# Routing-weight delivery to token slots through fp16 matmuls, and filler matmuls that keep the tensor engine busy during routing

A Trainium2 kernel in raw Bass, reviewed for correctness before it was run.

## The reference

~~~python
import numpy as np
import jax
import jax.numpy as jnp
def _softmax(x, axis=-1):
    return jax.nn.softmax(x, axis=axis)
def _gelu(x):
    return jax.nn.gelu(x, approximate=True)
def _silu(x):
    return jax.nn.silu(x)
def _sigmoid(x):
    return jax.nn.sigmoid(x)
def _layernorm(x, axis=-1, eps=1e-05):
    m = jnp.mean(x, axis=axis, keepdims=True)
    v = jnp.var(x, axis=axis, keepdims=True)
    return (x - m) / jnp.sqrt(v + eps)
def _scatter_add(tgt, idx, src, axis=0):
    return tgt.at[idx].add(src)
def _segment_sum(src, seg, n):
    return jax.ops.segment_sum(src, seg, n)
kernel_name = 'mk_xattn_ffn_d1_seqx_r4_37f202'
def setup_inputs(seed: int=0):
    np.random.seed(seed)
    _w = jnp.asarray
    def _rec_inputs():
        import jax
        import jax.numpy as jnp
        _rk = jax.random.key(seed)
        x = -0.0003929 + 0.9999 * jax.random.normal(jax.random.fold_in(_rk, 1), (8, 112, 256), jnp.float32)
        _lenS = 112 - jax.random.randint(jax.random.fold_in(_rk, 7), (8,), 0, max(1, 112 // 4) + 1, jnp.int32)
        _lenS2 = 375 - jax.random.randint(jax.random.fold_in(_rk, 8), (8,), 0, max(1, 375 // 4) + 1, jnp.int32)
        _ctx_1024P = jax.random.normal(jax.random.fold_in(_rk, 11), (8, 16, 256), jnp.float32)
        _ctx_1024c = jax.random.dirichlet(jax.random.fold_in(_rk, 511), 0.3 * jnp.ones((16,), jnp.float32), (8, 375))
        _ctx_1024t = jnp.einsum('bsk,bkd->bsd', _ctx_1024c, _ctx_1024P)
        _ctx_1024t = _ctx_1024t * jax.lax.rsqrt(jnp.mean(jnp.square(_ctx_1024t)) + 1e-12) * 0.953939
        ctx_1024 = 4.13588e-05 + 0.999923 * (_ctx_1024t + 0.3 * jax.random.normal(jax.random.fold_in(_rk, 611), (8, 375, 256), jnp.float32))
        return (x, ctx_1024)
    x, ctx_1024 = _rec_inputs()
    def _L0_xattn_setup():
        import jax, jax.numpy as jnp
        import numpy as np
        key = jax.random.key(seed)
        k1, k2 = jax.random.split(key)
        B, L, V, D = (8, 512, 256, 256)
        hidden_states = jax.random.normal(k1, (B, L, D), dtype=jnp.float32)
        visual_hidden_state = jax.random.normal(k2, (B, V, D), dtype=jnp.float32)
        return {'hidden_states': hidden_states, 'visual_hidden_state': visual_hidden_state}
    _L0_xattn_all = _L0_xattn_setup()
    _L0_xattn_in = {k: v for k, v in _L0_xattn_all.items() if k in ()}
    del _L0_xattn_all
    def _L0_ffn_setup():
        import jax, jax.numpy as jnp
        import numpy as np
        NUM_EXPERTS = 8
        N_EMBD = 256
        D_FF = 4 * N_EMBD
        B, S = (4, 512)
        key = jax.random.key(seed)
        ks = jax.random.split(key, 6)
        x = jax.random.normal(ks[0], (B, S, N_EMBD), dtype=jnp.float32)
        gate_w = jax.random.normal(ks[1], (N_EMBD, NUM_EXPERTS), dtype=jnp.float32) * 0.02
        w1 = jax.random.normal(ks[2], (NUM_EXPERTS, N_EMBD, D_FF), dtype=jnp.float32) * 0.02
        b1 = jnp.zeros((NUM_EXPERTS, D_FF), dtype=jnp.float32)
        w2 = jax.random.normal(ks[3], (NUM_EXPERTS, D_FF, N_EMBD), dtype=jnp.float32) * 0.02
        b2 = jnp.zeros((NUM_EXPERTS, N_EMBD), dtype=jnp.float32)
        return {'x': x, 'gate_w': gate_w, 'w1': w1, 'b1': b1, 'w2': w2, 'b2': b2}
    _L0_ffn_all = _L0_ffn_setup()
    _L0_ffn_in = {k: v for k, v in _L0_ffn_all.items() if k in ('gate_w', 'w1', 'b1', 'w2', 'b2')}
    del _L0_ffn_all
    return {'x': x, 'ctx_1024': ctx_1024, 'L0_ffn_gate_w': _L0_ffn_in['gate_w'], 'L0_ffn_w1': _L0_ffn_in['w1'], 'L0_ffn_b1': _L0_ffn_in['b1'], 'L0_ffn_w2': _L0_ffn_in['w2'], 'L0_ffn_b2': _L0_ffn_in['b2']}
def reference(x, ctx_1024, L0_ffn_gate_w, L0_ffn_w1, L0_ffn_b1, L0_ffn_w2, L0_ffn_b2):
    import jax
    import jax.numpy as jnp
    def _L0_xattn_ref(hidden_states, visual_hidden_state):
        import jax, jax.numpy as jnp
        import numpy as np
        scores = jnp.einsum('bld,bvd->blv', hidden_states, visual_hidden_state)
        probs = jax.nn.softmax(scores, axis=-1)
        return jnp.einsum('blv,bvd->bld', probs, visual_hidden_state)
    def _L0_ffn_ref(x, gate_w, w1, b1, w2, b2):
        import jax, jax.numpy as jnp
        import numpy as np
        NUM_EXPERTS = 8
        N_EMBD = 256
        D_FF = 4 * N_EMBD
        B, S = (4, 512)
        Bb, Ss, D = x.shape
        x_flat = x.reshape(-1, D)
        router_logits = x_flat @ gate_w
        router_probs = jax.nn.softmax(router_logits, axis=-1)
        expert_idx = jnp.argmax(router_probs, axis=-1)
        expert_w = jnp.take_along_axis(router_probs, expert_idx[:, None], axis=1)[:, 0]
        out = jnp.zeros_like(x_flat)
        for e in range(NUM_EXPERTS):
            h = jax.nn.gelu(x_flat @ w1[e] + b1[e], approximate=False)
            y = h @ w2[e] + b2[e]
            sel = expert_idx == e
            out = out + jnp.where(sel, expert_w, 0.0)[:, None] * y
        return out.reshape(Bb, Ss, D)
    x = x + _L0_xattn_ref(_layernorm(x, axis=-1), ctx_1024)
    x = x + _L0_ffn_ref(_layernorm(x, axis=-1), L0_ffn_gate_w, L0_ffn_w1, L0_ffn_b1, L0_ffn_w2, L0_ffn_b2)
    return x
_drawn_inputs = setup_inputs
def setup_inputs(seed=0):
    import zlib
    import numpy as np
    out = dict(_drawn_inputs(seed))
    spreads = {'L0_ffn_b1': (0.0, 0.8), 'L0_ffn_b2': (0.0, 0.678)}
    factors = {'L0_ffn_gate_w': 3.27, 'L0_ffn_w1': 4.435, 'L0_ffn_w2': 4.143}
    for name, (base, spread) in spreads.items():
        noise = np.random.default_rng([zlib.crc32(name.encode()), seed]).standard_normal(out[name].shape)
        drawn = base * np.exp(spread * noise) if base else spread * noise
        out[name] = jnp.asarray(drawn.astype(out[name].dtype))
    for name, factor in factors.items():
        out[name] = (out[name] * factor).astype(out[name].dtype)
    return out
~~~

## The kernel before

This version passed the check below.

~~~python
from contextlib import ExitStack
import concourse.bass as bass
from concourse import mybir
F32 = mybir.dt.float32
F16 = mybir.dt.float16
I32 = mybir.dt.int32
ALU = mybir.AluOpType
ACT = mybir.ActivationFunctionType
AX = mybir.AxisListType.X
P = 128
EPS = 1e-5
SPLIT = 3
def xattn_moe(nc, x, ctx_in, gate_w, w1, b1, w2, b2, out):
    B, L, D = x.shape
    V = ctx_in.shape[1]
    NE, _, F = w1.shape
    DC, FC = D // P, F // P
    VP = V // SPLIT
    T = B * L
    NT = (T + NE * (P - 1)) // P
    LEAST = -(-T // P)
    HEAD = 2
    DIRECT = 4
    WARMING = 9
    CONSTS = 11
    ROW = D + 2
    PAIRS = (NT + 1) // 2
    NX = 2 * PAIRS + 3
    PASS = 1024
    COLS = 512
    assert D == DC * P and F == FC * P and VP * SPLIT == V and T < PASS and L <= P
    table = nc.dram_tensor("token_table", [T, ROW], F32).ap()
    out_rows = out.rearrange("b l d -> (b l) d")
    with ExitStack() as stack:
        def sb(name, shape, dt=F32):
            return stack.enter_context(nc.sbuf_tensor(name, shape, dt))
        def ps(name, shape, dt=F32):
            return stack.enter_context(nc.psum_tensor(name, shape, dt))
        def sem(name):
            return stack.enter_context(nc.semaphore(name))
        w1_sb = sb("w1_sb", [P, 2, DC, F])
        w2_sb = sb("w2_sb", [P, NE, FC, D])
        gate_sb = sb("gate_sb", [P, DC, NE])
        b1_rows = sb("b1_rows", [NE * FC, P])
        b1T = sb("b1T", [P, NE * FC])
        b2_sb = sb("b2_sb", [P, NE, D])
        ident = sb("ident", [P, P])
        before = sb("before", [L, P], F16)
        ones16 = sb("ones16", [L, P], F16)
        slot_iota = sb("slot_iota", [L, P])
        tile_iota = sb("tile_iota", [L, NX])
        expert_iota = sb("expert_iota", [L, NE])
        full_tiles = sb("full_tiles", [P, B])
        token_no = sb("token_no", [L, B])
        zeros = sb("zeros", [P, NE])
        gelu_table = sb("gelu_table", [P, 1])
        x_sb = sb("x_sb", [L, B, D])
        ctx_sb = sb("ctx_sb", [VP, B, SPLIT, D])
        ctx_stage = sb("ctx_stage", [VP, SPLIT, D])
        ctxT = sb("ctxT", [P, DC, SPLIT * VP])
        stat1 = sb("stat1", [L, B, 6])
        mv1 = sb("mv1", [L, B, 2])
        var1 = sb("var1", [L, B])
        rstd1 = sb("rstd1", [L, B])
        var2 = sb("var2", [L, 1])
        mv2 = sb("mv2", [L, 2])
        power = sb("power", [L, B])
        xn = sb("xn", [L, D])
        xnT = sb("xnT", [P, DC, L])
        nmax = sb("nmax", [L, 1])
        probs = sb("probs", [L, SPLIT * VP])
        prob_sum = sb("prob_sum", [L, 1])
        prob_rec = sb("prob_rec", [L, 1])
        probsT = sb("probsT", [VP, SPLIT, L])
        tok = sb("tok", [L, B, ROW])
        stat2 = sb("stat2", [L, 6])
        x2n = sb("x2n", [L, D])
        x2T = sb("x2T", [P, DC, L])
        lmax = sb("lmax", [L, B])
        shifted = sb("shifted", [L, B, NE])
        lexp = sb("lexp", [L, B, NE])
        lsum = sb("lsum", [L, B])
        weight = sb("weight", [L, B])
        is_max = sb("is_max", [L, B, NE])
        keyed = sb("keyed", [L, B, NE])
        key = sb("key", [L, B])
        chosen = sb("chosen", [L, B, NE], F16)
        more = sb("more", [P, NE, B])
        ntiles = sb("ntiles", [P, NE])
        tile_end = sb("tile_end", [P, NE])
        tile_start = sb("tile_start", [P, NE])
        place = sb("place", [L, B, NE])
        mine = sb("mine", [L, B, NE])
        pos = sb("pos", [L, B])
        pos_i = sb("pos_i", [L, B], I32)
        slot_i = sb("slot_i", [L, B], I32)
        tile_i = sb("tile_i", [L, B], I32)
        slot_hot = sb("slot_hot", [L, B, P], F16)
        slot_hot32 = sb("slot_hot32", [L, B, P])
        tile_hot = sb("tile_hot", [L, B, NX])
        tile_tok = sb("tile_tok", [L, B, NX], F16)
        tile_weight = sb("tile_weight", [L, B, NX])
        past = sb("past", [1, NX, NE])
        tile_expert = sb("tile_expert", [1, NX])
        tile_expert_i = sb("tile_expert_i", [1, NX], I32)
        tiles_left = sb("tiles_left", [1, NE], I32)
        slot_token = sb("slot_token", [P, NX], I32)
        slot_weight = sb("slot_weight", [P, NX])
        rows = sb("rows", [P, ROW])
        xs = sb("xs", [P, D])
        xsT = sb("xsT", [P, DC, P])
        actT = sb("actT", [P, 2, FC, P])
        res = sb("res", [P, D])
        base = sb("base", [P, NX, D])
        gather_from = sb("gather_from", [P, 1], I32)
        scatter_to = sb("scatter_to", [P, 1], I32)
        bank = [ps(f"bank{i}", [P, COLS]) for i in range(4)]
        pair = [ps(f"pair{i}", [P, 2 * COLS]) for i in range(2)]
        VN = SPLIT * VP
        ctxT_ps = pair[0]
        scores_ps = bank[0][0:L, 0:VN]
        probsT_ps = bank[1][0:VP, 0:SPLIT * L]
        values_ps = bank[2][0:L, 0:D]
        xnT_ps = bank[3][:, 0:DC * L]
        x2T_ps = pair[1][:, 0:DC * L]
        logit_ps = pair[1][0:L, COLS:COLS + B * NE]
        rank_ps = bank[0][:, 0:(B + 1) * NE]
        token_ps = bank[1][:, 0:NX]
        b1T_ps = bank[3][:, 0:NE * FC]
        weight_ps = pair[1][:, 0:NX]
        hid_ps = pair[0]
        y_ps = [bank[2][:, 0:D], bank[0][:, 0:D]]
        xsT_ps = bank[3][:, 0:DC * P]
        x_head, x_tail, ctx_head, ctx_second, ctx_tail = (
            sem(n) for n in ("x_head", "x_tail", "ctx_head", "ctx_second", "ctx_tail"))
        gate_loaded, b1_loaded, b2_loaded = sem("gate_loaded"), sem("b1_loaded"), sem("b2_loaded")
        w1_first, w1_fixed, w1_loaded, w2_even, w2_odd = (
            sem(n) for n in ("w1_first", "w1_fixed", "w1_loaded", "w2_even", "w2_odd"))
        w1_here, w2_here = sem("w1_here"), sem("w2_here")
        consts_pool, consts_dve = sem("consts_pool"), sem("consts_dve")
        (staged, xn_stat, xn_mv, xn_rstd, xn_ready, ctx_turned, xn_turned, xnT_ready, ctxT_ready, scored, max_ready,
         exp_ready, probs_turned, probsT_ready, valued, rec_ready, x1_ready, x2_stat, x2_mv, x2_rstd, x2_ready,
         x2_turned, x2T_ready, routed, row_stored) = (
            sem(n) for n in ("staged", "xn_stat", "xn_mv", "xn_rstd", "xn_ready", "ctx_turned", "xn_turned", "xnT_ready",
                             "ctxT_ready", "scored", "max_ready", "exp_ready", "probs_turned",
                             "probsT_ready", "valued", "rec_ready", "x1_ready", "x2_stat", "x2_mv", "x2_rstd",
                             "x2_ready", "x2_turned", "x2T_ready", "routed", "row_stored"))
        (route, chosen_ready, ranked, hot_ready, listed, slots_ready, experts_ready, shifted_ready, lexp_ready,
         hot32_ready, tile_weight_ready, weighed, b1_turned, b1T_ready, slots_marked, weight_ready) = (
            sem(n) for n in ("route", "chosen_ready", "ranked", "hot_ready", "listed", "slots_ready",
                             "experts_ready", "shifted_ready", "lexp_ready", "hot32_ready", "tile_weight_ready",
                             "weighed", "b1_turned", "b1T_ready", "slots_marked", "weight_ready"))
        (gathered, xs_ready, xs_turned, xsT_ready, hidden0, hidden1, gelu0, gelu1, projected, res_ready, scattered,
         rows_clear, from_ready, to_ready, base_ready, x1_kept) = (
            sem(n) for n in ("gathered", "xs_ready", "xs_turned", "xsT_ready", "hidden0", "hidden1", "gelu0",
                             "gelu1", "projected", "res_ready", "scattered", "rows_clear", "from_ready", "to_ready", "base_ready", "x1_kept"))
        xn_var, x2_var, power_set = sem("xn_var"), sem("x2_var"), sem("power_set")
        mean_kept = sem("mean_kept")
        def after_wait(engine):
            engine.nop(nofuse=True)
        block = stack.enter_context(nc.Block())
        def at_least(n, least):
            return not isinstance(n, int) or n >= least
        def below(n, end):
            return not isinstance(n, int) or n < end
        def expert_of(engine, j):
            return engine.value_load(tile_expert_i[0:1, bass.ds(j, 1)], min_val=0, max_val=NE - 1)
        def tiles_but(engine, n):
            return engine.value_load(tiles_left[0:1, NE - n:NE - n + 1], min_val=LEAST - n, max_val=NT - n)
        @block.sync
        def _(sp):
            MAIN = VP - VP % 16
            by_part = ctx_in.rearrange("b (p t) d -> p b t d", t=SPLIT)
            x_v = x.rearrange("b l d -> l b d")
            sp.dma_start(x_sb[:, 0:HEAD, :], x_v[:, 0:HEAD, :]).then_inc(x_head, 16)
            for lo, hi, loaded in ((0, 1, ctx_head), (1, 2, ctx_second), (2, B, ctx_tail)):
                sp.dma_start(ctx_sb[0:MAIN, lo:hi], by_part[0:MAIN, lo:hi]).then_inc(loaded, 16)
                sp.dma_start(ctx_sb[MAIN:VP, lo:hi], by_part[MAIN:VP, lo:hi]).then_inc(loaded, 16)
                if lo == 0:
                    sp.dma_start(x_sb[:, HEAD:B, :], x_v[:, HEAD:B, :]).then_inc(x_tail, 16)
            sp.dma_start(gate_sb[:], gate_w.rearrange("(c p) e -> p c e", p=P)).then_inc(gate_loaded, 16)
            sp.dma_start(w1_sb[:, 0], w1[0].rearrange("(c p) f -> p c f", p=P)).then_inc(w1_first, 16)
            sp.dma_start(b1_rows[:], b1.rearrange("e (c p) -> (e c) p", p=P)).then_inc(b1_loaded, 16)
            sp.dma_start(b2_sb[:], b2.unsqueeze(0).to_broadcast([P, NE, D])).then_inc(b2_loaded, 16)
            def load_w2(e, loaded):
                sp.dma_start(w2_sb[:, e], w2[e].rearrange("(c p) d -> p c d", p=P)).then_inc(loaded, 16)
            load_w2(0, w2_even)
            load_w2(1, w2_odd)
            with sp.Fori(1, NE // 2) as i:
                for q, loaded in ((0, w2_even), (1, w2_odd)):
                    sp.wait_ge(loaded, 16 * i)
                    sp.sem_inc(w2_here, 1)
                    load_w2(2 * i + q, loaded)
            for loaded in (w2_even, w2_odd):
                sp.wait_ge(loaded, 16 * (NE // 2))
                sp.sem_inc(w2_here, 1)
            sp.wait_ge(experts_ready, 2)
            sp.wait_ge(w1_first, 16)
            first = expert_of(sp, 0)
            with sp.If(first > 0):
                sp.dma_start(w1_sb[:, 0], w1[first].rearrange("(c p) f -> p c f", p=P)).then_inc(w1_fixed, 16)
                sp.wait_ge(w1_fixed, 16)
            sp.sem_inc(w1_here, 1)
            final = tiles_but(sp, 1)
            def load_w1(j, slot):
                e = expert_of(sp, j)
                sp.dma_start(w1_sb[:, slot], w1[e].rearrange("(c p) f -> p c f", p=P)).then_inc(w1_loaded, 16)
                sp.wait_ge(w1_loaded, 16 * j)
                sp.sem_inc(w1_here, 1)
            def load_after(j, slot):
                sp.wait_ge(hidden1, j + 1)
                load_w1(j + 2, slot)
            load_w1(1, 1)
            load_after(0, 0)
            load_after(1, 1)
            with sp.Fori(1, PAIRS) as i:
                for q in range(2):
                    with sp.If(2 * i + q < final - 1):
                        load_after(2 * i + q, q)
        @block.gpsimd
        def _(pool):
            pool.memset(ident[:], 0.0).then_inc(consts_pool, 1)
            pool.wait_ge(consts_pool, 1)
            pool.affine_select(out=ident[:], in_=ident[:], compare_op=ALU.not_equal, fill=1.0, base=0,
                               pattern=[[-1, P]], channel_multiplier=1).then_inc(consts_pool, 1)
            def inverse_std2(b):
                pool.wait_ge(x2_var, b + 1)
                pool.tensor_tensor(tok[:, b, D + 1:D + 2], var2[:], power[:, 0:1], ALU.pow).then_inc(x2_rstd, 1)
                pool.tensor_copy(tok[:, b, D:D + 1], mv2[:, 0:1]).then_inc(mean_kept, 1)
            def store(b):
                pool.wait_ge(x1_ready, b + 1)
                pool.wait_ge(mean_kept, b + 1)
                pool.dma_start(table[bass.ts(b, L), :], tok[:, b, :]).then_inc(row_stored, 16)
            pool.wait_ge(power_set, 1)
            pool.wait_ge(xn_var, 1)
            pool.tensor_tensor(rstd1[:, 0:HEAD], var1[:, 0:HEAD], power[:, 0:HEAD], ALU.pow).then_inc(xn_rstd, 1)
            pool.memset(before[:], 1.0).then_inc(consts_pool, 1)
            pool.wait_ge(consts_pool, 3)
            pool.affine_select(out=before[:], in_=before[:], compare_op=ALU.is_gt, fill=0.0, base=0,
                               pattern=[[1, P]], channel_multiplier=-1).then_inc(consts_pool, 1)
            pool.wait_ge(xn_var, 2)
            pool.tensor_tensor(rstd1[:, HEAD:B], var1[:, HEAD:B], power[:, HEAD:B], ALU.pow).then_inc(xn_rstd, 1)
            pool.memset(ones16[:], 1.0).then_inc(consts_pool, 1)
            pool.iota(slot_iota[:], [[1, P]], base=0, channel_multiplier=0,
                      allow_small_or_imprecise_dtypes=True).then_inc(consts_pool, 1)
            pool.iota(tile_iota[:], [[1, NX]], base=0, channel_multiplier=0,
                      allow_small_or_imprecise_dtypes=True).then_inc(consts_pool, 1)
            pool.iota(expert_iota[:], [[1, NE]], base=-NE, channel_multiplier=0,
                      allow_small_or_imprecise_dtypes=True).then_inc(consts_pool, 1)
            pool.iota(full_tiles[:], [[P, B]], base=0, channel_multiplier=0,
                      allow_small_or_imprecise_dtypes=True).then_inc(consts_pool, 1)
            pool.iota(token_no[:], [[L, B]], base=-PASS, channel_multiplier=1,
                      allow_small_or_imprecise_dtypes=True).then_inc(consts_pool, 1)
            inverse_std2(0)
            pool.memset(zeros[:], 0.0).then_inc(consts_pool, 1)
            pool.memset(rows[:], 0.0).then_inc(rows_clear, 1)
            store(0)
            with pool.Fori(1, B) as b:
                inverse_std2(b)
                store(b)
            pool.wait_ge(row_stored, 16 * B)
            pool.wait_ge(slots_ready, 1)
            def indices(to, j, made):
                pool.tensor_copy(to[:], slot_token[:, bass.ds(j, 1)]).then_inc(made, 1)
                pool.wait_ge(made, j + 1)
                after_wait(pool)
            def gather(j):
                if at_least(j, 1):
                    pool.wait_ge(gathered, 16 * j)
                    pool.wait_ge(x1_kept, j)
                indices(gather_from, j, from_ready)
                pool.indirect_dma_start(out=rows[:], out_offset=None, in_=table,
                                        in_offset=bass.IndirectOffsetOnAxis(ap=gather_from[:], axis=0),
                                        bounds_check=T - 1, oob_is_err=False).then_inc(gathered, 16)
            def scatter(j):
                if at_least(j, 1):
                    pool.wait_ge(scattered, 16 * j)
                pool.wait_ge(res_ready, j + 1)
                indices(scatter_to, j, to_ready)
                pool.indirect_dma_start(out=out_rows, in_=res[:], in_offset=None,
                                        out_offset=bass.IndirectOffsetOnAxis(ap=scatter_to[:], axis=0),
                                        bounds_check=T - 1, oob_is_err=False).then_inc(scattered, 16)
            pool.wait_ge(rows_clear, 1)
            for j in range(3):
                gather(j)
            final = tiles_but(pool, 1)
            for j in range(2):
                gather(j + 3)
                scatter(j)
            with pool.Fori(1, PAIRS) as i:
                for j in (2 * i, 2 * i + 1):
                    with pool.If(j <= final):
                        with pool.If(j < final - 2):
                            gather(j + 3)
                        scatter(j)
            pool.wait_ge(scattered, 16 * final + 16)
        @block.tensor
        def _(pe):
            def turn(b):
                if not at_least(b, DIRECT):
                    pe.wait_ge((ctx_head, ctx_second, ctx_tail, ctx_tail)[b], 32)
                    context = ctx_sb[:, b]
                else:
                    pe.wait_ge(staged, b - DIRECT + 1)
                    context = ctx_stage
                if at_least(b, 1):
                    pe.wait_ge(ctxT_ready, 2 * b)
                for c in range(DC):
                    for t in range(SPLIT):
                        last = pe.transpose(ctxT_ps[:, c * COLS + t * VP:c * COLS + (t + 1) * VP],
                                            context[:, t, bass.ts(c, P)], ident[0:VP, 0:VP])
                last.then_inc(ctx_turned, 1)
                pe.wait_ge(xn_ready, b + 1)
                for c in range(DC):
                    last = pe.transpose(xnT_ps[:, bass.ts(c, L)], xn[:, bass.ts(c, P)], ident[0:L, 0:L])
                last.then_inc(xn_turned, 1)
            def score(b):
                pe.wait_ge(ctxT_ready, 2 * b + 2)
                pe.wait_ge(xnT_ready, b + 1)
                for c in range(DC):
                    last = pe.matmul(scores_ps, xnT[:, c, :], ctxT[:, c, :], start=(c == 0), stop=(c == DC - 1))
                last.then_inc(scored, 1)
            def turn_probs(b):
                pe.wait_ge(exp_ready, b + 1)
                for t in range(SPLIT):
                    last = pe.transpose(probsT_ps[:, bass.ts(t, L)], probs[:, bass.ts(t, VP)], ident[0:L, 0:L])
                last.then_inc(probs_turned, 1)
            def value(b):
                pe.wait_ge(probsT_ready, b + 1)
                if at_least(b, 1):
                    pe.wait_ge(x1_ready, b)
                for t in range(SPLIT):
                    last = pe.matmul(values_ps, probsT[:, t, :], ctx_sb[:, b, t, :],
                                     start=(t == 0), stop=(t == SPLIT - 1))
                last.then_inc(valued, 1)
            def turn_x2(b):
                pe.wait_ge(x2_ready, b + 1)
                for c in range(DC):
                    last = pe.transpose(x2T_ps[:, bass.ts(c, L)], x2n[:, bass.ts(c, P)], ident[0:L, 0:L])
                last.then_inc(x2_turned, 1)
            def router(b):
                pe.wait_ge(x2T_ready, b + 1)
                for c in range(DC):
                    last = pe.matmul(logit_ps[:, bass.ds(b * NE, NE)], x2T[:, c, :], gate_sb[:, c, :], start=(c == 0), stop=(c == DC - 1))
                last.then_inc(routed, 1)
            def step(b):
                turn_probs(b)
                if below(b + 1, B):
                    score(b + 1)
                if below(b + 2, B):
                    turn(b + 2)
                value(b)
                if at_least(b - 2, 0):
                    router(b - 2)
                if at_least(b - 1, 0):
                    turn_x2(b - 1)
            pe.wait_ge(consts_pool, 2)
            with pe.Fori(0, 2):
                for _ in range(8):
                    pe.transpose(pair[1][:, 0:P], ident[:], ident[:])
            turn(0)
            score(0)
            turn(1)
            step(0)
            step(1)
            pe.wait_ge(gate_loaded, 16)
            with pe.Fori(2, B - 2) as b:
                step(b)
            step(B - 2)
            step(B - 1)
            router(B - 2)
            turn_x2(B - 1)
            router(B - 1)
            pe.wait_ge(b1_loaded, 16)
            pe.transpose(b1T_ps, b1_rows[:], ident[0:NE * FC, 0:NE * FC]).then_inc(b1_turned, 1)
            pe.wait_ge(chosen_ready, 1)
            pe.wait_ge(consts_pool, CONSTS)
            flat = chosen[:].rearrange("p b e -> p (b e)")
            pe.matmul(rank_ps[:, 0:B * NE], before[:], flat, start=True, stop=False, skip_group_check=True)
            for s in range(1, B + 1):
                last = pe.matmul(rank_ps[:, s * NE:(B + 1) * NE], ones16[:], flat[:, 0:(B + 1 - s) * NE],
                                 start=False, stop=(s == B), skip_group_check=True)
            last.then_inc(ranked, 1)
            pe.wait_ge(hot_ready, 1)
            for b in range(B):
                last = pe.matmul(token_ps, slot_hot[:, b, :], tile_tok[:, b, :], start=(b == 0), stop=(b == B - 1))
            last.then_inc(listed, 1)
            for _ in range(WARMING):
                pe.matmul(hid_ps[:, 0:COLS], ones16[:], slot_hot[:, 0:COLS // P, :], start=True, stop=True)
            def weigh():
                pe.wait_ge(hot32_ready, 1)
                pe.wait_ge(tile_weight_ready, 1)
                for b in range(B):
                    last = pe.matmul(weight_ps, slot_hot32[:, b, :], tile_weight[:, b, :], start=(b == 0), stop=(b == B - 1))
                last.then_inc(weighed, 1)
            def turn_xs(j):
                pe.wait_ge(xs_ready, j + 1)
                for c in range(DC):
                    last = pe.transpose(xsT_ps[:, bass.ts(c, P)], xs[:, bass.ts(c, P)], ident[:])
                last.then_inc(xs_turned, 1)
            def layer1(j, slot):
                pe.wait_ge(w1_here, j + 1)
                pe.wait_ge(xsT_ready, j + 1)
                if at_least(j, 1):
                    pe.wait_ge(gelu1, j)
                for f in range(FC):
                    for c in range(DC):
                        last = pe.matmul(hid_ps[:, bass.ts(f, P)], w1_sb[:, slot, c, bass.ts(f, P)], xsT[:, c, :],
                                         start=(c == 0), stop=(c == DC - 1))
                    if f == FC // 2 - 1:
                        last.then_inc(hidden0, 1)
                last.then_inc(hidden1, 1)
            def layer2(j, slot):
                e = expert_of(pe, j)
                pe.wait_ge(w2_here, e + 1)
                if at_least(j, 2):
                    pe.wait_ge(res_ready, j - 1)
                for c in range(FC):
                    if c == 0:
                        pe.wait_ge(gelu0, j + 1)
                    if c == FC // 2:
                        pe.wait_ge(gelu1, j + 1)
                    last = pe.matmul(y_ps[slot], actT[:, slot, c, :], w2_sb[:, e, c, :], start=(c == 0), stop=(c == FC - 1))
                last.then_inc(projected, 1)
            pe.wait_ge(experts_ready, 2)
            final = tiles_but(pe, 1)
            pe.wait_ge(b1T_ready, 1)
            turn_xs(0)
            layer1(0, 0)
            weigh()
            turn_xs(1)
            for j in range(2):
                layer1(j + 1, 1 - j)
                turn_xs(j + 2)
                layer2(j, j)
            with pe.Fori(1, PAIRS) as i:
                for q in range(2):
                    j = 2 * i + q
                    with pe.If(j <= final):
                        with pe.If(j < final):
                            layer1(j + 1, 1 - q)
                        with pe.If(j < final - 1):
                            turn_xs(j + 2)
                        layer2(j, q)
        @block.scalar
        def _(sc):
            def ctx_back(b):
                sc.wait_ge(ctx_turned, b + 1)
                if at_least(b, 1):
                    sc.wait_ge(scored, b)
                for c in range(DC):
                    sc.activation(ctxT[:, c, :], ctxT_ps[:, c * COLS:c * COLS + VN], ACT.Copy).then_inc(ctxT_ready, 1)
            def xn_back(b):
                sc.wait_ge(xn_turned, b + 1)
                sc.activation(xnT[:].rearrange("p c l -> p (c l)"), xnT_ps, ACT.Copy).then_inc(xnT_ready, 1)
            def exps(b):
                if at_least(b, 1):
                    sc.wait_ge(rec_ready, b)
                sc.wait_ge(max_ready, b + 1)
                sc.activation(probs[:], scores_ps, ACT.Exp, bias=nmax[:], scale=1.0,
                              accum_out=prob_sum[:]).then_inc(exp_ready, 1)
            def probs_back(b):
                sc.wait_ge(probs_turned, b + 1)
                sc.activation(probsT[:].rearrange("p t l -> p (t l)"), probsT_ps, ACT.Copy).then_inc(probsT_ready, 1)
            def x2_back(b):
                sc.wait_ge(x2_turned, b + 1)
                sc.activation(x2T[:].rearrange("p c l -> p (c l)"), x2T_ps, ACT.Copy).then_inc(x2T_ready, 1)
            def step(b):
                probs_back(b)
                if below(b + 1, B):
                    exps(b + 1)
                if below(b + 2, B):
                    ctx_back(b + 2)
                    xn_back(b + 2)
                if at_least(b - 1, 0):
                    x2_back(b - 1)
            ctx_back(0)
            xn_back(0)
            exps(0)
            ctx_back(1)
            xn_back(1)
            step(0)
            step(1)
            with sc.Fori(2, B - 2) as b:
                step(b)
            step(B - 2)
            step(B - 1)
            x2_back(B - 1)
            sc.wait_ge(shifted_ready, 1)
            sc.activation(lexp[:], shifted[:], ACT.Exp).then_inc(lexp_ready, 1)
            sc.wait_ge(slots_marked, 1)
            sc.activation(slot_hot32[:], slot_hot[:], ACT.Copy).then_inc(hot32_ready, 1)
            sc.wait_ge(b1_turned, 1)
            sc.activation(b1T[:], b1T_ps, ACT.Copy).then_inc(b1T_ready, 1)
            sc.activation(gelu_table[:], zeros[:, 0:1], ACT.Gelu)
            def gelus(j, slot):
                e = expert_of(sc, j)
                for half, hidden, done in ((0, hidden0, gelu0), (1, hidden1, gelu1)):
                    sc.wait_ge(hidden, j + 1)
                    if half == 0 and at_least(j, 2):
                        sc.wait_ge(projected, j - 1)
                    for f in range(half * FC // 2, (half + 1) * FC // 2):
                        last = sc.activation(actT[:, slot, f, :], hid_ps[:, bass.ts(f, P)], ACT.Gelu,
                                             bias=b1T[:, bass.ds(e * FC + f, 1)], scale=1.0)
                    last.then_inc(done, 1)
            sc.wait_ge(b1T_ready, 1)
            sc.wait_ge(experts_ready, 2)
            final = tiles_but(sc, 1)
            gelus(0, 0)
            gelus(1, 1)
            gelus(2, 0)
            gelus(3, 1)
            with sc.Fori(1, PAIRS) as i:
                for q in range(2):
                    with sc.If(2 * i + q < final - 1):
                        gelus(2 * i + q + 2, q)
        @block.vector
        def _(dve):
            def statistics(lo, hi):
                for b in range(lo, hi):
                    dve.bn_stats(stat1[:, b, :], x_sb[:, b, :]).then_inc(xn_stat, 1)
                for b in range(lo, hi):
                    dve.wait_ge(xn_stat, b + 1)
                    dve.bn_aggr(mv1[:, b, :], stat1[:, b, :]).then_inc(xn_mv, 1)
                dve.wait_ge(xn_mv, hi)
                dve.tensor_scalar(var1[:, lo:hi], mv1[:, lo:hi, 1], EPS, None, ALU.add).then_inc(xn_var, 1)
            def normalise(b):
                if at_least(b, 1):
                    dve.wait_ge(xn_turned, b)
                dve.tensor_scalar(xn[:], x_sb[:, b, :], mv1[:, b, 0:1], rstd1[:, bass.ds(b, 1)], ALU.subtract,
                                  ALU.mult).then_inc(xn_ready, 1)
            def stage(b):
                if at_least(b, DIRECT + 1):
                    dve.wait_ge(ctx_turned, b)
                dve.tensor_copy(ctx_stage[:], ctx_sb[:, b]).then_inc(staged, 1)
            def score_max(b):
                dve.wait_ge(scored, b + 1)
                dve.tensor_reduce(nmax[:], scores_ps, AX, ALU.max, negate=True).then_inc(max_ready, 1)
            def reciprocal_sum(b):
                dve.wait_ge(exp_ready, b + 1)
                dve.reciprocal(prob_rec[:], prob_sum[:]).then_inc(rec_ready, 1)
            def residual(b):
                dve.wait_ge(rec_ready, b + 1)
                dve.wait_ge(valued, b + 1)
                dve.scalar_tensor_tensor(out=tok[:, b, 0:D], in0=values_ps, scalar=prob_rec[:, 0:1],
                                         in1=x_sb[:, b, :], op0=ALU.mult, op1=ALU.add).then_inc(x1_ready, 1)
                dve.wait_ge(x1_ready, b + 1)
                after_wait(dve)
                dve.bn_stats(stat2[:], tok[:, b, 0:D]).then_inc(x2_stat, 1)
                dve.wait_ge(x2_stat, b + 1)
                if at_least(b, 1):
                    dve.wait_ge(mean_kept, b)
                after_wait(dve)
                dve.bn_aggr(mv2[:], stat2[:]).then_inc(x2_mv, 1)
                dve.wait_ge(x2_mv, b + 1)
                dve.tensor_scalar(var2[:], mv2[:, 1:2], EPS, None, ALU.add).then_inc(x2_var, 1)
            def normalise2(b):
                dve.wait_ge(x2_rstd, b + 1)
                if at_least(b, 1):
                    dve.wait_ge(x2_turned, b)
                dve.tensor_scalar(x2n[:], tok[:, b, 0:D], mv2[:, 0:1], tok[:, b, D + 1:D + 2], ALU.subtract,
                                  ALU.mult).then_inc(x2_ready, 1)
            def step(b):
                reciprocal_sum(b)
                if below(b + 1, B):
                    score_max(b + 1)
                if at_least(b - 1, 0):
                    normalise2(b - 1)
                if below(b + 3, B):
                    if at_least(b + 3, DIRECT):
                        stage(b + 3)
                    normalise(b + 3)
                residual(b)
            dve.memset(power[:], -0.5).then_inc(power_set, 1)
            dve.wait_ge(x_head, 16)
            statistics(0, HEAD)
            dve.wait_ge(xn_rstd, 1)
            normalise(0)
            normalise(1)
            dve.wait_ge(x_tail, 16)
            statistics(HEAD, B)
            score_max(0)
            dve.wait_ge(xn_rstd, 2)
            normalise(2)
            step(0)
            dve.wait_ge(ctx_tail, 32)
            step(1)
            step(2)
            with dve.Fori(3, B - 3) as b:
                step(b)
            for b in range(B - 3, B):
                step(b)
            normalise2(B - 1)
            steps = 0
            def result(ins):
                nonlocal steps
                steps += 1
                ins.then_inc(route, 1)
                return steps
            def over(ap, n):
                return ap.unsqueeze(2).to_broadcast([ap.shape[0], ap.shape[1], n])
            def under(ap, n):
                return ap.unsqueeze(1).to_broadcast([ap.shape[0], n, ap.shape[1]])
            logits = logit_ps.rearrange("p (b e) -> p b e", e=NE)
            dve.wait_ge(routed, B)
            s = result(dve.tensor_reduce(lmax[:], logits, AX, ALU.max))
            dve.wait_ge(consts_pool, CONSTS)
            dve.wait_ge(route, s)
            s = result(dve.tensor_tensor(is_max[:], logits, over(lmax[:], NE), ALU.is_ge))
            dve.wait_ge(route, s)
            s = result(dve.tensor_tensor(keyed[:], is_max[:], under(expert_iota[:], B), ALU.mult))
            dve.wait_ge(route, s)
            s = result(dve.tensor_reduce(key[:], keyed[:], AX, ALU.min))
            dve.wait_ge(route, s)
            dve.tensor_tensor(chosen[:], under(expert_iota[:], B), over(key[:], NE), ALU.is_equal).then_inc(chosen_ready, 1)
            dve.tensor_tensor(shifted[:], logits, over(lmax[:], NE), ALU.subtract).then_inc(shifted_ready, 1)
            dve.wait_ge(ranked, 1)
            s = result(dve.tensor_tensor(more[:], over(rank_ps[:, B * NE:(B + 1) * NE], B), under(full_tiles[:], NE),
                                         ALU.is_gt))
            dve.wait_ge(route, s)
            s = result(dve.tensor_reduce(ntiles[:], more[:], AX, ALU.add))
            dve.wait_ge(route, s)
            dve.wait_ge(lexp_ready, 1)
            result(dve.tensor_reduce(lsum[:], lexp[:], AX, ALU.add))
            s = result(dve.tensor_tensor_scan(tile_end[:], ntiles[:], zeros[:], 0.0, ALU.add, ALU.add))
            dve.wait_ge(route, s)
            dve.reciprocal(weight[:], lsum[:]).then_inc(weight_ready, 1)
            s = result(dve.tensor_tensor(tile_start[:], tile_end[:], ntiles[:], ALU.subtract))
            dve.wait_ge(route, s)
            s = result(dve.scalar_tensor_tensor(out=place[:], in0=under(tile_start[0:L, :], B), scalar=float(P),
                                                in1=rank_ps[0:L, 0:B * NE].rearrange("p (b e) -> p b e", e=NE),
                                                op0=ALU.mult, op1=ALU.add))
            dve.wait_ge(route, s)
            dve.wait_ge(chosen_ready, 1)
            s = result(dve.tensor_tensor(mine[:], place[:], chosen[:], ALU.mult))
            dve.wait_ge(route, s)
            s = result(dve.tensor_reduce(pos[:], mine[:], AX, ALU.add))
            dve.wait_ge(route, s)
            s = result(dve.tensor_copy(pos_i[:], pos[:]))
            dve.wait_ge(route, s)
            result(dve.tensor_scalar(tile_i[:], pos_i[:], 7, None, ALU.logical_shift_right))
            s = result(dve.tensor_scalar(slot_i[:], pos_i[:], P - 1, None, ALU.bitwise_and))
            dve.wait_ge(route, s)
            s = result(dve.tensor_tensor(tile_hot[:], under(tile_iota[:], B), over(tile_i[:], NX), ALU.is_equal))
            dve.tensor_tensor(slot_hot[:], under(slot_iota[:], B), over(slot_i[:], P), ALU.is_equal).then_inc(slots_marked, 1)
            dve.wait_ge(route, s)
            dve.tensor_tensor(tile_tok[:], tile_hot[:], over(token_no[:], NX), ALU.mult).then_inc(hot_ready, 1)
            dve.wait_ge(weight_ready, 1)
            dve.tensor_tensor(tile_weight[:], tile_hot[:], over(weight[:], NX), ALU.mult).then_inc(tile_weight_ready, 1)
            s = result(dve.tensor_tensor(past[:], over(tile_iota[0:1, :], NE), under(tile_end[0:1, :], NX), ALU.is_ge))
            dve.wait_ge(listed, 1)
            dve.tensor_scalar(slot_token[:], token_ps, float(PASS), None, ALU.add).then_inc(slots_ready, 1)
            dve.wait_ge(route, s)
            s = result(dve.tensor_reduce(tile_expert[:], past[:], AX, ALU.add))
            dve.tensor_scalar(tiles_left[:], expert_iota[0:1, :], tile_end[0:1, NE - 1:NE], None, ALU.add
                              ).then_inc(experts_ready, 1)
            dve.wait_ge(route, s)
            dve.tensor_scalar(tile_expert_i[:], tile_expert[:], float(NE - 1), None, ALU.min).then_inc(experts_ready, 1)
            dve.wait_ge(experts_ready, 2)
            final = tiles_but(dve, 1)
            def tile_in(j):
                dve.wait_ge(gathered, 16 * j + 16)
                if at_least(j, 1):
                    dve.wait_ge(xs_turned, j)
                dve.tensor_scalar(xs[:], rows[:, 0:D], rows[:, D:D + 1], rows[:, D + 1:D + 2],
                                  ALU.subtract, ALU.mult).then_inc(xs_ready, 1)
                dve.tensor_copy(base[:, bass.ds(j, 1), :].rearrange("p a d -> p (a d)"), rows[:, 0:D]
                                ).then_inc(x1_kept, 1)
            def xs_back(j):
                dve.wait_ge(xs_turned, j + 1)
                if at_least(j, 1):
                    dve.wait_ge(hidden1, j)
                dve.tensor_copy(xsT[:].rearrange("p c s -> p (c s)"), xsT_ps).then_inc(xsT_ready, 1)
            def result_out(j, slot):
                e = expert_of(dve, j)
                kept = base[:, bass.ds(j, 1), :].rearrange("p a d -> p (a d)")
                tile_weight = slot_weight[:, bass.ds(j, 1)]
                dve.wait_ge(x1_kept, j + 1)
                after_wait(dve)
                dve.scalar_tensor_tensor(out=kept, in0=b2_sb[:, e, :], scalar=tile_weight, in1=kept,
                                         op0=ALU.mult, op1=ALU.add).then_inc(base_ready, 1)
                dve.wait_ge(base_ready, j + 1)
                dve.wait_ge(projected, j + 1)
                if at_least(j, 1):
                    dve.wait_ge(scattered, 16 * j)
                dve.scalar_tensor_tensor(out=res[:], in0=y_ps[slot], scalar=tile_weight, in1=kept,
                                         op0=ALU.mult, op1=ALU.add).then_inc(res_ready, 1)
            tile_in(0)
            xs_back(0)
            tile_in(1)
            xs_back(1)
            tile_in(2)
            dve.wait_ge(weighed, 1)
            s = result(dve.tensor_copy(slot_weight[:], weight_ps))
            dve.wait_ge(route, s)
            dve.wait_ge(b2_loaded, 16)
            for j in range(2):
                xs_back(j + 2)
                tile_in(j + 3)
                result_out(j, j)
            with dve.Fori(1, PAIRS) as i:
                for q in range(2):
                    j = 2 * i + q
                    with dve.If(j <= final):
                        with dve.If(j < final - 1):
                            xs_back(j + 2)
                        with dve.If(j < final - 2):
                            tile_in(j + 3)
                        result_out(j, q)
_INS = ['x', 'ctx_1024', 'L0_ffn_gate_w', 'L0_ffn_w1', 'L0_ffn_b1', 'L0_ffn_w2', 'L0_ffn_b2']
def kernel(**inputs):
    import numpy as _np
    import concourse.bacc as _bacc
    from concourse.bass_utils import run_bass_kernel_spmd as _run
    nc = _bacc.Bacc("TRN2", target_bir_lowering=False, num_devices=1)
    arrays, args = {}, []
    for name in _INS:
        a = _np.ascontiguousarray(inputs[name])
        arrays[f"in_{name}_dram"] = a
        args.append(nc.dram_tensor(f"in_{name}_dram", a.shape, mybir.dt.from_np(a.dtype), kind="ExternalInput").ap())
    shape = arrays["in_x_dram"].shape
    args.append(nc.dram_tensor("out_0_dram", shape, F32, kind="ExternalOutput").ap())
    xattn_moe(nc, *args)
    r = _run(nc, [arrays], core_ids=[0])
    return r.results[0]["out_0_dram"]
~~~

## The change

The expert weight of each token used to reach its slot through an fp32 one-hot matmul, which needed an fp32 copy of `slot_hot` made on ScalarE. The new version splits each weight into three fp16 parts, scaled by 4096 so that nothing is lost. It sends all three through one fp16 matmul per batch with the existing `slot_hot` and adds them up again on VectorE. The split is interleaved with the routing chain so that it fills waiting time. The old warming matmuls become `keep_busy` groups on a constant `filler` tile, placed in gaps where TensorE would otherwise idle during routing.

~~~diff
--- before.py
+++ after.py
@@ -20,13 +20,13 @@
     NT = (T + NE * (P - 1)) // P
     LEAST = -(-T // P)
     HEAD = 2
     DIRECT = 4
-    WARMING = 9
-    CONSTS = 11
+    CONSTS = 12
     ROW = D + 2
     PAIRS = (NT + 1) // 2
     NX = 2 * PAIRS + 3
+    SCALE = 4096.0
     PASS = 1024
     COLS = 512
     assert D == DC * P and F == FC * P and VP * SPLIT == V and T < PASS and L <= P
     table = nc.dram_tensor("token_table", [T, ROW], F32).ap()
@@ -46,8 +46,9 @@
         b2_sb = sb("b2_sb", [P, NE, D])
         ident = sb("ident", [P, P])
         before = sb("before", [L, P], F16)
         ones16 = sb("ones16", [L, P], F16)
+        filler = sb("filler", [L, COLS], F16)
         slot_iota = sb("slot_iota", [L, P])
         tile_iota = sb("tile_iota", [L, NX])
         expert_iota = sb("expert_iota", [L, NE])
         full_tiles = sb("full_tiles", [P, B])
@@ -95,18 +96,20 @@
         pos_i = sb("pos_i", [L, B], I32)
         slot_i = sb("slot_i", [L, B], I32)
         tile_i = sb("tile_i", [L, B], I32)
         slot_hot = sb("slot_hot", [L, B, P], F16)
-        slot_hot32 = sb("slot_hot32", [L, B, P])
         tile_hot = sb("tile_hot", [L, B, NX])
         tile_tok = sb("tile_tok", [L, B, NX], F16)
-        tile_weight = sb("tile_weight", [L, B, NX])
+        weight_parts = sb("weight_parts", [L, B, 3], F16)
+        weight_rest = sb("weight_rest", [L, 2, B])
+        tile_weight = sb("tile_weight", [L, B, 3, NX], F16)
         past = sb("past", [1, NX, NE])
         tile_expert = sb("tile_expert", [1, NX])
         tile_expert_i = sb("tile_expert_i", [1, NX], I32)
         tiles_left = sb("tiles_left", [1, NE], I32)
         slot_token = sb("slot_token", [P, NX], I32)
         slot_weight = sb("slot_weight", [P, NX])
+        slot_rest = sb("slot_rest", [P, NX])
         rows = sb("rows", [P, ROW])
         xs = sb("xs", [P, D])
         xsT = sb("xsT", [P, DC, P])
         actT = sb("actT", [P, 2, FC, P])
@@ -126,9 +129,9 @@
         logit_ps = pair[1][0:L, COLS:COLS + B * NE]
         rank_ps = bank[0][:, 0:(B + 1) * NE]
         token_ps = bank[1][:, 0:NX]
         b1T_ps = bank[3][:, 0:NE * FC]
-        weight_ps = pair[1][:, 0:NX]
+        weight_ps = pair[1][:, 0:3 * NX]
         hid_ps = pair[0]
         y_ps = [bank[2][:, 0:D], bank[0][:, 0:D]]
         xsT_ps = bank[3][:, 0:DC * P]
         x_head, x_tail, ctx_head, ctx_second, ctx_tail = (
@@ -145,12 +148,12 @@
                              "ctxT_ready", "scored", "max_ready", "exp_ready", "probs_turned",
                              "probsT_ready", "valued", "rec_ready", "x1_ready", "x2_stat", "x2_mv", "x2_rstd",
                              "x2_ready", "x2_turned", "x2T_ready", "routed", "row_stored"))
         (route, chosen_ready, ranked, hot_ready, listed, slots_ready, experts_ready, shifted_ready, lexp_ready,
-         hot32_ready, tile_weight_ready, weighed, b1_turned, b1T_ready, slots_marked, weight_ready) = (
+         tile_weight_ready, weighed, b1_turned, b1T_ready) = (
             sem(n) for n in ("route", "chosen_ready", "ranked", "hot_ready", "listed", "slots_ready",
-                             "experts_ready", "shifted_ready", "lexp_ready", "hot32_ready", "tile_weight_ready",
-                             "weighed", "b1_turned", "b1T_ready", "slots_marked", "weight_ready"))
+                             "experts_ready", "shifted_ready", "lexp_ready", "tile_weight_ready",
+                             "weighed", "b1_turned", "b1T_ready"))
         (gathered, xs_ready, xs_turned, xsT_ready, hidden0, hidden1, gelu0, gelu1, projected, res_ready, scattered,
          rows_clear, from_ready, to_ready, base_ready, x1_kept) = (
             sem(n) for n in ("gathered", "xs_ready", "xs_turned", "xsT_ready", "hidden0", "hidden1", "gelu0",
                              "gelu1", "projected", "res_ready", "scattered", "rows_clear", "from_ready", "to_ready", "base_ready", "x1_kept"))
@@ -240,8 +243,9 @@
                                pattern=[[1, P]], channel_multiplier=-1).then_inc(consts_pool, 1)
             pool.wait_ge(xn_var, 2)
             pool.tensor_tensor(rstd1[:, HEAD:B], var1[:, HEAD:B], power[:, HEAD:B], ALU.pow).then_inc(xn_rstd, 1)
             pool.memset(ones16[:], 1.0).then_inc(consts_pool, 1)
+            pool.memset(filler[:], 1.0).then_inc(consts_pool, 1)
             pool.iota(slot_iota[:], [[1, P]], base=0, channel_multiplier=0,
                       allow_small_or_imprecise_dtypes=True).then_inc(consts_pool, 1)
             pool.iota(tile_iota[:], [[1, NX]], base=0, channel_multiplier=0,
                       allow_small_or_imprecise_dtypes=True).then_inc(consts_pool, 1)
@@ -353,8 +357,11 @@
                 if at_least(b - 2, 0):
                     router(b - 2)
                 if at_least(b - 1, 0):
                     turn_x2(b - 1)
+            def keep_busy(n):
+                for _ in range(4 * n):
+                    pe.matmul(hid_ps[:, 0:COLS], ones16[:], filler[:], start=True, stop=True)
             pe.wait_ge(consts_pool, 2)
             with pe.Fori(0, 2):
                 for _ in range(8):
                     pe.transpose(pair[1][:, 0:P], ident[:], ident[:])
@@ -363,37 +370,37 @@
             turn(1)
             step(0)
             step(1)
             pe.wait_ge(gate_loaded, 16)
+            pe.wait_ge(consts_pool, CONSTS)
             with pe.Fori(2, B - 2) as b:
                 step(b)
             step(B - 2)
             step(B - 1)
             router(B - 2)
+            keep_busy(1)
             turn_x2(B - 1)
             router(B - 1)
             pe.wait_ge(b1_loaded, 16)
             pe.transpose(b1T_ps, b1_rows[:], ident[0:NE * FC, 0:NE * FC]).then_inc(b1_turned, 1)
+            keep_busy(1)
             pe.wait_ge(chosen_ready, 1)
-            pe.wait_ge(consts_pool, CONSTS)
             flat = chosen[:].rearrange("p b e -> p (b e)")
             pe.matmul(rank_ps[:, 0:B * NE], before[:], flat, start=True, stop=False, skip_group_check=True)
             for s in range(1, B + 1):
                 last = pe.matmul(rank_ps[:, s * NE:(B + 1) * NE], ones16[:], flat[:, 0:(B + 1 - s) * NE],
                                  start=False, stop=(s == B), skip_group_check=True)
             last.then_inc(ranked, 1)
+            keep_busy(3)
             pe.wait_ge(hot_ready, 1)
             for b in range(B):
                 last = pe.matmul(token_ps, slot_hot[:, b, :], tile_tok[:, b, :], start=(b == 0), stop=(b == B - 1))
             last.then_inc(listed, 1)
-            for _ in range(WARMING):
-                pe.matmul(hid_ps[:, 0:COLS], ones16[:], slot_hot[:, 0:COLS // P, :], start=True, stop=True)
-            def weigh():
-                pe.wait_ge(hot32_ready, 1)
-                pe.wait_ge(tile_weight_ready, 1)
-                for b in range(B):
-                    last = pe.matmul(weight_ps, slot_hot32[:, b, :], tile_weight[:, b, :], start=(b == 0), stop=(b == B - 1))
-                last.then_inc(weighed, 1)
+            pe.wait_ge(tile_weight_ready, 1)
+            for b in range(B):
+                last = pe.matmul(weight_ps, slot_hot[:, b, :], tile_weight[:, b, :, :], start=(b == 0), stop=(b == B - 1))
+            last.then_inc(weighed, 1)
+            keep_busy(3)
             def turn_xs(j):
                 pe.wait_ge(xs_ready, j + 1)
                 for c in range(DC):
                     last = pe.transpose(xsT_ps[:, bass.ts(c, P)], xs[:, bass.ts(c, P)], ident[:])
@@ -426,9 +433,8 @@
             final = tiles_but(pe, 1)
             pe.wait_ge(b1T_ready, 1)
             turn_xs(0)
             layer1(0, 0)
-            weigh()
             turn_xs(1)
             for j in range(2):
                 layer1(j + 1, 1 - j)
                 turn_xs(j + 2)
@@ -487,10 +493,8 @@
             step(B - 1)
             x2_back(B - 1)
             sc.wait_ge(shifted_ready, 1)
             sc.activation(lexp[:], shifted[:], ACT.Exp).then_inc(lexp_ready, 1)
-            sc.wait_ge(slots_marked, 1)
-            sc.activation(slot_hot32[:], slot_hot[:], ACT.Copy).then_inc(hot32_ready, 1)
             sc.wait_ge(b1_turned, 1)
             sc.activation(b1T[:], b1T_ps, ACT.Copy).then_inc(b1T_ready, 1)
             sc.activation(gelu_table[:], zeros[:, 0:1], ACT.Gelu)
             def gelus(j, slot):
@@ -623,31 +627,35 @@
             dve.wait_ge(lexp_ready, 1)
             result(dve.tensor_reduce(lsum[:], lexp[:], AX, ALU.add))
             s = result(dve.tensor_tensor_scan(tile_end[:], ntiles[:], zeros[:], 0.0, ALU.add, ALU.add))
             dve.wait_ge(route, s)
-            dve.reciprocal(weight[:], lsum[:]).then_inc(weight_ready, 1)
+            result(dve.reciprocal(weight[:], lsum[:]))
             s = result(dve.tensor_tensor(tile_start[:], tile_end[:], ntiles[:], ALU.subtract))
             dve.wait_ge(route, s)
+            result(dve.tensor_copy(weight_parts[:, :, 0], weight[:]))
             s = result(dve.scalar_tensor_tensor(out=place[:], in0=under(tile_start[0:L, :], B), scalar=float(P),
                                                 in1=rank_ps[0:L, 0:B * NE].rearrange("p (b e) -> p b e", e=NE),
                                                 op0=ALU.mult, op1=ALU.add))
             dve.wait_ge(route, s)
             dve.wait_ge(chosen_ready, 1)
+            result(dve.tensor_tensor(weight_rest[:, 0, :], weight[:], weight_parts[:, :, 0], ALU.subtract))
             s = result(dve.tensor_tensor(mine[:], place[:], chosen[:], ALU.mult))
             dve.wait_ge(route, s)
+            result(dve.tensor_scalar(weight_parts[:, :, 1], weight_rest[:, 0, :], SCALE, None, ALU.mult))
             s = result(dve.tensor_reduce(pos[:], mine[:], AX, ALU.add))
             dve.wait_ge(route, s)
+            result(dve.scalar_tensor_tensor(out=weight_rest[:, 1, :], in0=weight_rest[:, 0, :], scalar=SCALE,
+                                            in1=weight_parts[:, :, 1], op0=ALU.mult, op1=ALU.subtract))
             s = result(dve.tensor_copy(pos_i[:], pos[:]))
             dve.wait_ge(route, s)
+            result(dve.tensor_copy(weight_parts[:, :, 2], weight_rest[:, 1, :]))
             result(dve.tensor_scalar(tile_i[:], pos_i[:], 7, None, ALU.logical_shift_right))
             s = result(dve.tensor_scalar(slot_i[:], pos_i[:], P - 1, None, ALU.bitwise_and))
             dve.wait_ge(route, s)
             s = result(dve.tensor_tensor(tile_hot[:], under(tile_iota[:], B), over(tile_i[:], NX), ALU.is_equal))
-            dve.tensor_tensor(slot_hot[:], under(slot_iota[:], B), over(slot_i[:], P), ALU.is_equal).then_inc(slots_marked, 1)
+            dve.tensor_tensor(slot_hot[:], under(slot_iota[:], B), over(slot_i[:], P), ALU.is_equal)
             dve.wait_ge(route, s)
             dve.tensor_tensor(tile_tok[:], tile_hot[:], over(token_no[:], NX), ALU.mult).then_inc(hot_ready, 1)
-            dve.wait_ge(weight_ready, 1)
-            dve.tensor_tensor(tile_weight[:], tile_hot[:], over(weight[:], NX), ALU.mult).then_inc(tile_weight_ready, 1)
             s = result(dve.tensor_tensor(past[:], over(tile_iota[0:1, :], NE), under(tile_end[0:1, :], NX), ALU.is_ge))
             dve.wait_ge(listed, 1)
             dve.tensor_scalar(slot_token[:], token_ps, float(PASS), None, ALU.add).then_inc(slots_ready, 1)
             dve.wait_ge(route, s)
@@ -655,10 +663,23 @@
             dve.tensor_scalar(tiles_left[:], expert_iota[0:1, :], tile_end[0:1, NE - 1:NE], None, ALU.add
                               ).then_inc(experts_ready, 1)
             dve.wait_ge(route, s)
             dve.tensor_scalar(tile_expert_i[:], tile_expert[:], float(NE - 1), None, ALU.min).then_inc(experts_ready, 1)
+            dve.tensor_tensor(tile_weight[:], tile_hot[:].unsqueeze(2).to_broadcast([L, B, 3, NX]),
+                              weight_parts[:].unsqueeze(3).to_broadcast([L, B, 3, NX]), ALU.mult
+                              ).then_inc(tile_weight_ready, 1)
             dve.wait_ge(experts_ready, 2)
             final = tiles_but(dve, 1)
+            parts = weight_ps.rearrange("p (k j) -> p k j", k=3)
+            dve.wait_ge(weighed, 1)
+            s = result(dve.tensor_copy(slot_weight[:], parts[:, 2, :]))
+            dve.wait_ge(route, s)
+            s = result(dve.tensor_tensor(slot_rest[:], slot_weight[:], parts[:, 1, :], ALU.add))
+            dve.wait_ge(route, s)
+            s = result(dve.scalar_tensor_tensor(out=slot_weight[:], in0=slot_rest[:], scalar=1.0 / SCALE,
+                                                in1=parts[:, 0, :], op0=ALU.mult, op1=ALU.add))
+            dve.wait_ge(route, s)
+            dve.wait_ge(b2_loaded, 16)
             def tile_in(j):
                 dve.wait_ge(gathered, 16 * j + 16)
                 if at_least(j, 1):
                     dve.wait_ge(xs_turned, j)
@@ -689,12 +710,8 @@
             xs_back(0)
             tile_in(1)
             xs_back(1)
             tile_in(2)
-            dve.wait_ge(weighed, 1)
-            s = result(dve.tensor_copy(slot_weight[:], weight_ps))
-            dve.wait_ge(route, s)
-            dve.wait_ge(b2_loaded, 16)
             for j in range(2):
                 xs_back(j + 2)
                 tile_in(j + 3)
                 result_out(j, j)
~~~

## The check

The check is the build for the chip, then a run in the instruction-level simulator with its race detector on. The run must end, and the outputs must be finite and agree with the reference within bounds. The ways it can end:

A. it passes
B. a data race: two accesses to the same memory (SBUF, PSUM or DRAM) that nothing orders, a PSUM bank conflict among them
C. a semaphore race: a wait that different increments can meet, or an increment or clear that is not ordered with a wait and can change what the wait sees
D. deadlock or hang: instructions wait on each other for ever, whether the build finds the cycle, the simulator stops, or the run times out
E. NaN or inf turns up in an output or on the way
F. wrong values: finite, but they differ from the reference by more than the check allows
G. a read of memory that was never written or still holds another tile's data, or an access out of bounds
H. the build refuses the kernel: no space, an operand or instruction that the hardware rules do not allow, or a check of the builder such as low-precision accumulation
I. the chip stops the program with an error

## The review, before the run

Sizes: B=8, L=112, NE=8, VP=125, NT=14, PAIRS=7, NX=17, so `weight_ps` is 51 columns wide.

**Filler matmuls into `hid_ps`.** This is the riskiest addition, because `hid_ps` and `ctxT_ps` are both `pair[0]`. The first `keep_busy(1)` follows `router(B - 2)`. The last ScalarE read of `ctxT_ps` is `ctx_back(7)`. PE has already passed `pe.wait_ge(ctxT_ready, 2 * b + 2)` with b=7, which is 16, in `score(7)` inside `step(6)`. `ctxT_ready` rises twice per batch, so 16 means both copies of batch 7 are done. Nobody reads the filler results, and `layer1(0)` overwrites them later on the same engine.

**`consts_pool` count.** The increments are ident 2, before 2, ones16, filler, five iotas and zeros, which is 12 = `CONSTS`. The PE wait now stands before `pe.Fori(2, B - 2)`. The twelfth increment follows `inverse_std2(0)`, which needs `x2_var` 1. VectorE's `step(0)` supplies that from `value(0)`, `score(1)` and `turn(2)`, all in PE's `step(0)`. PE waits after `step(1)`, so there is no cycle. `filler` and `ones16` are complete before their first use.

**The weight chain on VectorE.** Each read needs an earlier `route` wait, since program order alone does not make it safe.
- `weight` precedes `tile_start`, whose count is waited for before part 0 is copied.
- Part 0 is covered by the wait on `place`, before `weight_rest[:, 0, :]` reads it.
- Rest 0 is covered by the wait on `mine`, and part 1 by the wait on `pos`.
- Rest 1 is covered by the wait on `pos_i`, and part 2 by the wait on `slot_i`.
- `tile_hot` is waited for before `tile_tok`, hence before `tile_weight`.

Only VectorE raises `route`, in order, so no other increment can meet these waits.

**`slot_hot` without its own increment.** PE reads it after `hot_ready`, which the later `tile_tok` instruction raises. The earlier version's token matmuls relied on this same order.

**ScalarE after losing `slots_marked`.** Its read of `zeros` for `gelu_table` is still ordered. `shifted_ready` comes from VectorE after `dve.wait_ge(consts_pool, CONSTS)`.

**`weight_ps`.** It shares a bank with `x2T_ps`. PE passed `x2T_ready` 8 in `router(7)` before writing there. The logits lie in the other bank of `pair[1]`. Nothing writes `weight_ps` after the group, so the three VectorE reads after `weighed` are safe.

**Deadlock.** PE raises `listed` before it waits for `tile_weight_ready`. VectorE needs `listed`, then issues `tile_weight`, and only then waits for `weighed`. The earlier `b2_loaded` wait rests on a DMA that SP issues unconditionally. Pool's gathers need `slots_ready`, raised before these waits.

**Shapes and layout.** The moving operand `tile_weight[:, b, :, :]` is 3×17 into a 2-D output; the old warming matmul also mixed a 3-D operand with a 2-D output. Columns run k·17+j, matching `"p (k j) -> p k j"`. The `tile_weight` multiply has three free dimensions; the Trainium skill's DVE page on scalar operands gives the tensor-tensor layout as three 3-D patterns, with partitions held separately. Each VectorE operation takes at most one PSUM input. SBUF use falls by dropping `slot_hot32`.

**Numerics.** The weight lies in [1/8, 1]. Rounding to fp16 leaves at most about 2^-12, or about 1 after scaling. The scaled rest is a multiple of 2^-14 or coarser, so the second residual fits fp16 without underflow. The one-hot product moves the parts exactly, and (p2 + p1)/4096 + p0 restores the fp32 weight. `slot_rest` separates the read and rewrite of `slot_weight`, with a wait each time.

**Least trusted place:** the three-free-dimension broadcast multiply with mixed dtypes. Next is the `pair[0]` reuse, which line `score(7)` closes.

Chances: A 91%, B 3%, C 1%, D 1%, E 0.5%, F 1%, G 0.5%, H 1.5%, I 0.5%.

Forecast: A.

## The result

The version passed the check.

## Why

The pass fits the orderings below. No run with a part left out is shown, so every slip named here is "not run".

**Filler in `pair[0]`.** `keep_busy` writes `hid_ps[:, 0:COLS]`, the first of the two banks that `ctxT_ps` used for batch transposes. ScalarE's last read of `ctxT_ps` is `ctx_back(7)`. PE reaches the first filler after `score(7)`, inside `step(6)`, which waits `pe.wait_ge(ctxT_ready, 2 * b + 2)`, a count of 16. `ctxT_ready` rises twice per batch, so 16 means both copies of batch 7 are done. A filler placed between `turn(7)` and that score would have had nothing to hold it behind ScalarE's reads of batch 7.

**`CONSTS` = 12.** Pool raises `consts_pool` for ident (2), `before` (2), `ones16`, `filler`, five iotas and `zeros`. Had the constant stayed 11, the count could be met without `zeros`, the last of these. VectorE's scan and ScalarE's `gelu_table` would then have had no `consts_pool` count to cover their read of it, only later Pool increments such as `x2_rstd`. PE now takes this wait after `step(1)`. The twelfth increment waits last on `x2_var` 1, and the matmuls and transposes behind that are already in PE's earlier code, so no cycle forms.

**Moving the weight matmul.** On PE the group now stands before `turn_xs(0)`. On VectorE `dve.wait_ge(weighed, 1)` now stands before `tile_in(0)`. The VectorE move depends on the PE move. Suppose PE had kept the group after `layer1(0, 0)`, as in the earlier version. PE would have waited in `turn_xs(0)` for `xs_ready`, which `tile_in(0)` raises. VectorE would have waited for `weighed` before reaching `tile_in(0)`, and neither could go on.

In the new order VectorE raises `tile_weight_ready` before it waits for `weighed`. PE raises `listed` before it waits for `tile_weight_ready`. That closes the exchange.

**The three-part split.** Every write of `weight`, `weight_parts` and `weight_rest` has a `route` increment. At each `dve.wait_ge(route, s)`, `s` is the whole number of `route` increments issued so far, so the wait covers the unassigned `result(...)` calls as well as the last one. Dropping `result` from one of them, say the copy into `weight_parts[:, :, 0]`, would leave its reader resting on the wait for a later VectorE instruction, here `place`. The Trainium skill's page "VectorE: DVE Perf Modes" says that program order alone does not make a same-engine read-after-write safe, and reports that a semaphore or one intervening instruction removed the stale reads it measured.

**Numbers.** The weight is about 1/8 to 1. With rounding to nearest, the fp16 residue is at most 2^-12, so the scaled one is at most 1. For a weight of 1/8 or more it is a multiple of 2^-14. The second residue is at most 2^-12 on the same grid, which fp16 holds. One-hot sums move the parts exactly, since each slot receives at most one token.

A scale of 1 would have put low bits as small as 2^-26 into fp16, below its subnormal step of 2^-24. The columns run k·17+j on both sides, matching `"p (k j) -> p k j"` with `k=3`.

**`weight_ps`.** It reuses the bank of `x2T_ps`. `router(7)` waits for `x2T_ready` 8 before PE writes there again, and nothing writes the bank afterwards.

**Not settled.** The pass shows agreement within bounds. It does not show that the rebuilt weight equals the fp32 one bit for bit, nor that the new order is faster.

## On a chip

The simulator pass does not show whether the constant-operand `keep_busy` groups hold the tensor engine's clock up through the routing gaps. The Trainium skill's page "TensorE: Matmul & The Clock Gate" ties that clock to a free-running activity window and says that all-ones operands do not trip the peak-current limiter, so the gain needs a timed run. The code also lets PE read `slot_hot` on the strength of `hot_ready`, raised by a later VectorE instruction; the earlier version did the same, and no chip run of either is shown.

## The review in hindsight

The forecast was right. The deciding step was tying the filler's bank to a count: "PE has already passed `pe.wait_ge(ctxT_ready, 2 * b + 2)` with b=7, which is 16, in `score(7)`". The other was listing all twelve `consts_pool` increments and tracing the last one back to PE code that stands before the new wait. The chain of `route` waits was followed part by part, and the exactness of the split was worked out with powers of two.

Two small flaws stand. The review credits the page on scalar operands with keeping partitions separate from the three 3-D patterns. That page only names the layout as three 3-D patterns. The separate channel count is on the SBUF page. The place it trusted least, the broadcast multiply, therefore rested on a loose citation, though the build accepted it.

The deadlock paragraph shows that the new order is free of a cycle but does not say that the VectorE move needs the PE move, which is the sharpest hazard of this edit.

## What to carry to other kernels

When scratch matmuls are added to a PSUM bank that had other uses, find the last reader of that bank and the semaphore value that proves it has finished before the first scratch write. When an initialising instruction is added to a shared counter, recount every increment and check that the full count can be reached from the code that precedes each wait. When a producer and its consumer's wait are both moved, each on its own engine, check the two moves as a pair. When a value is split into narrow parts, bound each residue and its smallest bit against the narrow format.
